# Rescheduling of the Gram matmuls, gather pacing and the last tiles in a semaphore-synchronised DLRM tower kernel

A Trainium2 kernel in raw Bass, reviewed for correctness before it was run.

## The reference

~~~python
import numpy as np
import jax
import jax.numpy as jnp
def _softmax(x, axis=-1):
    return jax.nn.softmax(x, axis=axis)
def _gelu(x):
    return jax.nn.gelu(x, approximate=True)
def _silu(x):
    return jax.nn.silu(x)
def _sigmoid(x):
    return jax.nn.sigmoid(x)
def _layernorm(x, axis=-1, eps=1e-05):
    m = jnp.mean(x, axis=axis, keepdims=True)
    v = jnp.var(x, axis=axis, keepdims=True)
    return (x - m) / jnp.sqrt(v + eps)
def _scatter_add(tgt, idx, src, axis=0):
    return tgt.at[idx].add(src)
def _segment_sum(src, seg, n):
    return jax.ops.segment_sum(src, seg, n)
kernel_name = 'mk_dlrm_tower_d1_rec_r8_55f27a'
def setup_inputs(seed: int=0):
    np.random.seed(seed)
    _w = jnp.asarray
    def _rec_inputs():
        import jax
        import jax.numpy as jnp
        _tk = jax.random.key(seed)
        ids = jnp.stack([jax.random.randint(jax.random.fold_in(_tk, 200 + f), (2048,), 0, v, jnp.int32) for f, v in enumerate([1000, 1000, 12500, 1000, 1250, 125000, 1250, 12500, 1000, 1250, 12500, 1000, 12500, 1000, 1250, 1000, 1250, 12500, 1000, 12500, 1000, 1250, 12500, 1250, 1000, 1000])], axis=1)
        tbl_0 = 0.05 * jax.random.normal(jax.random.fold_in(_tk, 500 + 0), (1000, 128), jnp.float32)
        tbl_1 = 0.05 * jax.random.normal(jax.random.fold_in(_tk, 500 + 1), (1000, 128), jnp.float32)
        tbl_2 = 0.05 * jax.random.normal(jax.random.fold_in(_tk, 500 + 2), (12500, 128), jnp.float32)
        tbl_3 = 0.05 * jax.random.normal(jax.random.fold_in(_tk, 500 + 3), (1000, 128), jnp.float32)
        tbl_4 = 0.05 * jax.random.normal(jax.random.fold_in(_tk, 500 + 4), (1250, 128), jnp.float32)
        tbl_5 = 0.05 * jax.random.normal(jax.random.fold_in(_tk, 500 + 5), (125000, 128), jnp.float32)
        tbl_6 = 0.05 * jax.random.normal(jax.random.fold_in(_tk, 500 + 6), (1250, 128), jnp.float32)
        tbl_7 = 0.05 * jax.random.normal(jax.random.fold_in(_tk, 500 + 7), (12500, 128), jnp.float32)
        tbl_8 = 0.05 * jax.random.normal(jax.random.fold_in(_tk, 500 + 8), (1000, 128), jnp.float32)
        tbl_9 = 0.05 * jax.random.normal(jax.random.fold_in(_tk, 500 + 9), (1250, 128), jnp.float32)
        tbl_10 = 0.05 * jax.random.normal(jax.random.fold_in(_tk, 500 + 10), (12500, 128), jnp.float32)
        tbl_11 = 0.05 * jax.random.normal(jax.random.fold_in(_tk, 500 + 11), (1000, 128), jnp.float32)
        tbl_12 = 0.05 * jax.random.normal(jax.random.fold_in(_tk, 500 + 12), (12500, 128), jnp.float32)
        tbl_13 = 0.05 * jax.random.normal(jax.random.fold_in(_tk, 500 + 13), (1000, 128), jnp.float32)
        tbl_14 = 0.05 * jax.random.normal(jax.random.fold_in(_tk, 500 + 14), (1250, 128), jnp.float32)
        tbl_15 = 0.05 * jax.random.normal(jax.random.fold_in(_tk, 500 + 15), (1000, 128), jnp.float32)
        tbl_16 = 0.05 * jax.random.normal(jax.random.fold_in(_tk, 500 + 16), (1250, 128), jnp.float32)
        tbl_17 = 0.05 * jax.random.normal(jax.random.fold_in(_tk, 500 + 17), (12500, 128), jnp.float32)
        tbl_18 = 0.05 * jax.random.normal(jax.random.fold_in(_tk, 500 + 18), (1000, 128), jnp.float32)
        tbl_19 = 0.05 * jax.random.normal(jax.random.fold_in(_tk, 500 + 19), (12500, 128), jnp.float32)
        tbl_20 = 0.05 * jax.random.normal(jax.random.fold_in(_tk, 500 + 20), (1000, 128), jnp.float32)
        tbl_21 = 0.05 * jax.random.normal(jax.random.fold_in(_tk, 500 + 21), (1250, 128), jnp.float32)
        tbl_22 = 0.05 * jax.random.normal(jax.random.fold_in(_tk, 500 + 22), (12500, 128), jnp.float32)
        tbl_23 = 0.05 * jax.random.normal(jax.random.fold_in(_tk, 500 + 23), (1250, 128), jnp.float32)
        tbl_24 = 0.05 * jax.random.normal(jax.random.fold_in(_tk, 500 + 24), (1000, 128), jnp.float32)
        tbl_25 = 0.05 * jax.random.normal(jax.random.fold_in(_tk, 500 + 25), (1000, 128), jnp.float32)
        _rk = jax.random.fold_in(_tk, 7)
        r_dense_proj = -0.000520686 + 1.00062 * jax.random.normal(jax.random.fold_in(_rk, 101), (2048, 128), jnp.float32)
        W_top1 = 0.0405887 * jax.random.normal(jax.random.fold_in(_tk, 801), (607, 512), jnp.float32)
        W_top2 = 0.0441942 * jax.random.normal(jax.random.fold_in(_tk, 802), (512, 256), jnp.float32)
        W_top3 = 0.0625 * jax.random.normal(jax.random.fold_in(_tk, 803), (256, 1), jnp.float32)
        b_top1 = jnp.zeros((512,), jnp.float32)
        b_top2 = jnp.zeros((256,), jnp.float32)
        return (r_dense_proj, ids, tbl_0, tbl_1, tbl_2, tbl_3, tbl_4, tbl_5, tbl_6, tbl_7, tbl_8, tbl_9, tbl_10, tbl_11, tbl_12, tbl_13, tbl_14, tbl_15, tbl_16, tbl_17, tbl_18, tbl_19, tbl_20, tbl_21, tbl_22, tbl_23, tbl_24, tbl_25, W_top1, b_top1, W_top2, b_top2, W_top3)
    r_dense_proj, ids, tbl_0, tbl_1, tbl_2, tbl_3, tbl_4, tbl_5, tbl_6, tbl_7, tbl_8, tbl_9, tbl_10, tbl_11, tbl_12, tbl_13, tbl_14, tbl_15, tbl_16, tbl_17, tbl_18, tbl_19, tbl_20, tbl_21, tbl_22, tbl_23, tbl_24, tbl_25, W_top1, b_top1, W_top2, b_top2, W_top3 = _rec_inputs()
    def _L0_rec_setup():
        import jax, jax.numpy as jnp
        import numpy as np
        key = jax.random.key(seed)
        k1, k2 = jax.random.split(key)
        B, N_SPARSE, D = (2048, 26, 128)
        dense_proj = jax.random.normal(k1, (B, D), dtype=jnp.float32)
        sparse_embs = jax.random.normal(k2, (B, N_SPARSE, D), dtype=jnp.float32)
        return {'dense_proj': dense_proj, 'sparse_embs': sparse_embs}
    _L0_rec_all = _L0_rec_setup()
    _L0_rec_in = {k: v for k, v in _L0_rec_all.items() if k in ()}
    del _L0_rec_all
    return {'r_dense_proj': r_dense_proj, 'ids': ids, 'tbl_0': tbl_0, 'tbl_1': tbl_1, 'tbl_2': tbl_2, 'tbl_3': tbl_3, 'tbl_4': tbl_4, 'tbl_5': tbl_5, 'tbl_6': tbl_6, 'tbl_7': tbl_7, 'tbl_8': tbl_8, 'tbl_9': tbl_9, 'tbl_10': tbl_10, 'tbl_11': tbl_11, 'tbl_12': tbl_12, 'tbl_13': tbl_13, 'tbl_14': tbl_14, 'tbl_15': tbl_15, 'tbl_16': tbl_16, 'tbl_17': tbl_17, 'tbl_18': tbl_18, 'tbl_19': tbl_19, 'tbl_20': tbl_20, 'tbl_21': tbl_21, 'tbl_22': tbl_22, 'tbl_23': tbl_23, 'tbl_24': tbl_24, 'tbl_25': tbl_25, 'W_top1': W_top1, 'b_top1': b_top1, 'W_top2': W_top2, 'b_top2': b_top2, 'W_top3': W_top3}
def reference(r_dense_proj, ids, tbl_0, tbl_1, tbl_2, tbl_3, tbl_4, tbl_5, tbl_6, tbl_7, tbl_8, tbl_9, tbl_10, tbl_11, tbl_12, tbl_13, tbl_14, tbl_15, tbl_16, tbl_17, tbl_18, tbl_19, tbl_20, tbl_21, tbl_22, tbl_23, tbl_24, tbl_25, W_top1, b_top1, W_top2, b_top2, W_top3):
    import jax
    import jax.numpy as jnp
    def _L0_rec_ref(dense_proj, sparse_embs):
        import jax, jax.numpy as jnp
        import numpy as np
        all_vecs = jnp.concatenate([dense_proj[:, None, :], sparse_embs], axis=1)
        n = all_vecs.shape[1]
        interactions = jnp.einsum('bnd,bmd->bnm', all_vecs, all_vecs)
        rows, cols = np.triu_indices(n, k=1)
        interact_flat = interactions[:, rows, cols]
        return jnp.concatenate([dense_proj, interact_flat], axis=1)
    e = jnp.stack([tbl_0[ids[:, 0]], tbl_1[ids[:, 1]], tbl_2[ids[:, 2]], tbl_3[ids[:, 3]], tbl_4[ids[:, 4]], tbl_5[ids[:, 5]], tbl_6[ids[:, 6]], tbl_7[ids[:, 7]], tbl_8[ids[:, 8]], tbl_9[ids[:, 9]], tbl_10[ids[:, 10]], tbl_11[ids[:, 11]], tbl_12[ids[:, 12]], tbl_13[ids[:, 13]], tbl_14[ids[:, 14]], tbl_15[ids[:, 15]], tbl_16[ids[:, 16]], tbl_17[ids[:, 17]], tbl_18[ids[:, 18]], tbl_19[ids[:, 19]], tbl_20[ids[:, 20]], tbl_21[ids[:, 21]], tbl_22[ids[:, 22]], tbl_23[ids[:, 23]], tbl_24[ids[:, 24]], tbl_25[ids[:, 25]]], axis=1)
    z = _L0_rec_ref(r_dense_proj, e)
    z = z.reshape(z.shape[0], -1)
    h = jnp.concatenate([z, r_dense_proj], axis=1)
    h = jnp.maximum(h @ W_top1 + b_top1, 0.0)
    h = jnp.maximum(h @ W_top2 + b_top2, 0.0)
    y = h @ W_top3
    return y
_drawn_inputs = setup_inputs
def setup_inputs(seed=0):
    import zlib
    import numpy as np
    out = dict(_drawn_inputs(seed))
    spreads = {'b_top1': (0.0, 0.1), 'b_top2': (0.0, 0.1)}
    factors = {}
    for name, (base, spread) in spreads.items():
        noise = np.random.default_rng([zlib.crc32(name.encode()), seed]).standard_normal(out[name].shape)
        drawn = base * np.exp(spread * noise) if base else spread * noise
        out[name] = jnp.asarray(drawn.astype(out[name].dtype))
    for name, factor in factors.items():
        out[name] = (out[name] * factor).astype(out[name].dtype)
    return out
~~~

## The kernel before

This version passed the check below.

~~~python
from contextlib import ExitStack
import numpy as np
import concourse.bass as bass
from concourse import mybir
F32 = mybir.dt.float32
F32R = mybir.dt.float32r
I32 = mybir.dt.int32
ACT = mybir.ActivationFunctionType
ALU = mybir.AluOpType
P = 128
D = 128
TABLES = 26
VECS = TABLES + 1
LOOKUPS = 10
LOOK_ROWS = 1000
LOOK_K = 125
LOOK_CH = LOOK_ROWS // LOOK_K
UNIT_CH = LOOK_CH // 2
LOAD_K = LOOK_K // 16 * 16
RAWS = 4
SLOTS = 5
HALF_UNITS = LOOKUPS // 2
GATHERS = TABLES - LOOKUPS
ROWS = GATHERS
ROW = 28
HALF = ROW // 2
FOLD = HALF - 1
QUAD = 32
PAIRS = VECS * (VECS - 1) // 2
CHUNKS = 3
CHUNK = PAIRS // CHUNKS
GROUP = 4
GROUPS = GATHERS // GROUP
HALF_GATHERS = GATHERS // 2
HALF_GROUPS = HALF_GATHERS // GROUP
DUOS = LOOKUPS // 2
DUO_BANK = (2, 0, 1, 0, 1)
DUO_BACK = (5, 3, 3, 2, 2)
EARLY = 4
PARTS = 4
GRAM_PARTS = tuple(QUAD * n // PARTS for n in range(PARTS + 1))
H1, H2 = 512, 256
Y_PARTS = P // QUAD
def pair_rows(fields):
    vector = [0] + [1 + f for f in fields]
    rows = []
    for i in range(FOLD):
        for p in range(VECS):
            a, b = (p, i + HALF) if p < i + HALF else (i, p - FOLD)
            a, b = sorted((vector[a], vector[b]))
            rows.append(a * VECS - a * (a + 1) // 2 + b - a - 1)
    return np.array(rows)
def build(nc, dense_rows, ids, look_ids, tables, look_tables, w1_dense, w1_pairs, b1, w2, b2, w3,
          fold_mask, identity, row_numbers, out):
    batch = dense_rows.shape[1]
    tiles = batch // P
    pairs = tiles // 2
    assert tiles % 2 == 0 and pairs >= 3 and len(tables) == GATHERS and GROUPS == 4
    PAIR = 2 * P
    with ExitStack() as ctx:
        def sb(name, shape, dt=F32):
            return ctx.enter_context(nc.sbuf_tensor(name, shape, dt))
        def psum(name, shape):
            return ctx.enter_context(nc.psum_tensor(name, shape, F32))
        def sem(name):
            return ctx.enter_context(nc.semaphore(name))
        ids_sb = sb("ids_sb", [P, tiles, GATHERS], I32)
        vecs = [sb(f"vecs{j}", [P, ROWS, D]) for j in range(2)]
        vecs_both = sb("vecs_T", [D, 2, P, ROW])
        vecs_T = [vecs_both[:, j, :, :] for j in range(2)]
        raw = [sb(f"raw{k}", [P, LOOK_CH * D]) for k in range(RAWS)]
        look_hi = sb("look_hi", [LOOK_K, LOOKUPS, LOOK_CH, D], F32R)
        look_lo = sb("look_lo", [LOOK_K, LOOKUPS, LOOK_CH, D], F32R)
        assert LOOKUPS % 2 == 0 and LOOKUPS % SLOTS == 0
        STEP_IDS = LOOKUPS // 2
        step_ids = [sb(f"step_ids{a}", [P, STEP_IDS, PAIR], I32) for a in range(2)]
        onehot = sb("onehot", [LOOK_K, SLOTS, UNIT_CH, PAIR], F32R)
        looked = sb("looked", [D, LOOKUPS, PAIR])
        row_no = sb("row_no", [P, LOOK_CH])
        gram_rows = sb("gram_rows", [P, 2, FOLD, QUAD])
        pair_rows_sb = sb("pair_rows_sb", [P, PAIRS])
        block_ip = pair_rows_sb[:, :].rearrange("p (i m) -> p i m", i=FOLD)
        dense_new = sb("dense_new", [D, PAIR])
        dense_T = sb("dense_T", [D, PAIR])
        pairs_T = sb("pairs_T", [P, CHUNKS, PAIR])
        h1_T = raw[3][:, 0:H1 // P * PAIR].rearrange("p (c b) -> p c b", c=H1 // P)
        h2_T = raw[0][:, 0:H2 // P * PAIR].rearrange("p (c b) -> p c b", c=H2 // P)
        y_rows = raw[1][:, 0:PAIR // Y_PARTS]
        w1_sb = sb("w1_sb", [P, 1 + CHUNKS, H1])
        w2_sb = sb("w2_sb", [P, H1 // P, H2])
        b2_sb = sb("b2_sb", [P, H2 // P])
        w3_sb = sb("w3_sb", [P, H2 // P, QUAD])
        ident = sb("ident", [P, P])
        mask = sb("mask", [P, FOLD, FOLD], I32)
        look_odd = psum("look_odd", [D, 512])
        vec_act = [psum(f"vec_act{j}", [P, GROUP, P]) for j in range(2)]
        gram = psum("gram", [P, QUAD, QUAD])
        small = psum("small", [P, 512])
        hid1 = psum("hid1", [P, 2, PAIR])
        look_bank = psum("look_ps", [D, 512])
        hid1_bank = hid1[:, :, :].rearrange("p o b -> p (o b)")
        look_ps = [look_bank[:, :], look_odd[:, :], hid1_bank]
        pairs_ps = small[:, 0:CHUNKS * P].rearrange("p (c b) -> p c b", c=CHUNKS)
        hid2 = hid1
        y_ps = small[:, 0:PAIR // Y_PARTS]
        pairs_end = look_bank[:, 0:CHUNKS * P].rearrange("p (c b) -> p c b", c=CHUNKS)
        gram_banks = gram[:, :, :].rearrange("p g n -> p (g n)")
        vec_banks = [bank[:, :, :].rearrange("p v b -> p (v b)") for bank in vec_act]
        hid1_end = [look_bank[:, 0:PAIR], gram_banks[:, 0:PAIR], gram_banks[:, 512:512 + PAIR], vec_banks[0][:, 0:PAIR]]
        hid2_end = [small[:, 0:PAIR], vec_banks[1][:, 0:PAIR]]
        y_ends = [hid1[:, 0, 0:PAIR // Y_PARTS], look_odd[:, 0:PAIR // Y_PARTS]]
        def raw_table(f):
            return raw[f % RAWS][0:LOOK_K, :].rearrange("p (c d) -> p c d", c=LOOK_CH)
        w1_dense_raw = raw[LOOKUPS % RAWS][:, 0:2 * H1].rearrange("p (c n) -> p c n", c=2)
        ids_in = sem("ids_in")
        dense_new_in, dense_in = sem("dense_new_in"), sem("dense_in")
        gathered = [[sem(f"gathered{j}_{h}") for h in range(2)] for j in range(2)]
        first_ids_in = sem("first_ids_in")
        step_ids_in = [sem(f"step_ids_in{a}") for a in range(2)]
        table_in = [sem(f"table_in{n}") for n in range(LOOKUPS)]
        table_high, table_split = sem("table_high"), sem("table_split")
        w1_dense_in = sem("w1_dense_in")
        onehot_made, onehot_used, looked_up = sem("onehot_made"), sem("onehot_used"), sem("looked_up")
        early_merged, late_merged = sem("early_merged"), sem("late_merged")
        gather_begun, fold_begun = sem("gather_begun"), sem("fold_begun")
        gram_half0, gram_half1 = sem("gram_half0"), sem("gram_half1")
        ident_in, weights_in, mask_in, row_no_in = sem("ident_in"), sem("weights_in"), sem("mask_in"), sem("row_no_in")
        dve_set, w1d_summed = sem("dve_set"), sem("w1d_summed")
        turned, copied = sem("turned"), sem("copied")
        dense_placed = sem("dense_placed")
        gram_ready, gram_turned = sem("gram_ready"), sem("gram_turned")
        half_turned, half_copied, folded = sem("half_turned"), sem("half_copied"), sem("folded")
        pairs_ready, pairs_copied = sem("pairs_ready"), sem("pairs_copied")
        h1_ready, h1_copied = sem("h1_ready"), sem("h1_copied")
        h2_ready, h2_copied = sem("h2_ready"), sem("h2_copied")
        y_ready, y_copied, y_out = sem("y_ready"), sem("y_copied"), sem("y_out")
        def at(n):
            return bass.ds(n * P, P)
        def positive(n):
            return not isinstance(n, int) or n > 0
        FIRST_TURN, SECOND_TURN = 4, 4
        def q_bank(j, q):
            return q % 2
        def units(a):
            return [(i, (a * LOOKUPS + i) // 2, (a * LOOKUPS + i) % 2) for i in range(LOOKUPS)]
        with nc.Block() as block:
            @block.sync
            def _(sp):
                def load_dense_new(pair):
                    if positive(pair):
                        sp.wait_ge(dense_placed, 2 * pair)
                    sp.dma_start(dense_new[:, :], dense_rows[:, bass.ds(pair * PAIR, PAIR)]).then_inc(dense_new_in, 16)
                def load_dense(pair):
                    if positive(pair):
                        sp.wait_ge(h1_ready, 2 * pair)
                    sp.dma_start(dense_T[:, :], dense_rows[:, bass.ds(pair * PAIR, PAIR)]).then_inc(dense_in, 16)
                def load_step(s, a, pair, tables=slice(0, STEP_IDS), loaded=None):
                    if positive(s - 1):
                        sp.wait_ge(onehot_made, LOOKUPS * (s - 1))
                    count = (tables.stop - tables.start) * PAIR
                    src = look_ids[a, bass.ds(pair * STEP_IDS * PAIR + tables.start * PAIR, count)]
                    sp.dma_start(step_ids[a][:, tables, :].rearrange("p f b -> p (f b)"),
                                 src.unsqueeze(0).broadcast_to([P, count])).then_inc(loaded or step_ids_in[a], 16)
                def load_table(f):
                    if f >= RAWS:
                        sp.wait_ge(table_split, f - RAWS + 1)
                    src = look_tables[f].rearrange("(p c) d -> p c d", c=LOOK_CH)
                    for rows in (slice(0, LOAD_K), slice(LOAD_K, LOOK_K)):
                        sp.dma_start(raw_table(f)[rows], src[rows]).then_inc(table_in[f], 16)
                def load_weight(dst, src):
                    sp.dma_start(dst, src).then_inc(weights_in, 16)
                sp.dma_start(ids_sb[:, :, :], ids).then_inc(ids_in, 16)
                sp.dma_start(row_no[:, :], row_numbers).then_inc(row_no_in, 16)
                load_step(0, 0, 0, slice(0, 1), first_ids_in)
                load_table(0)
                load_step(0, 0, 0, slice(1, STEP_IDS))
                load_table(1)
                sp.dma_start(ident[:, :], identity).then_inc(ident_in, 16)
                load_dense_new(0)
                load_table(2)
                load_step(1, 1, 0)
                load_table(3)
                for f in range(4, LOOKUPS):
                    load_table(f)
                load_dense(0)
                load_step(2, 0, 1)
                sp.dma_start(mask[:, :, :].rearrange("p i q -> p (i q)"), fold_mask).then_inc(mask_in, 16)
                load_weight(b2_sb[:, :], b2)
                load_weight(w3_sb[:, :, :].rearrange("p c n -> p (c n)"), w3)
                load_weight(w1_sb[0:CHUNK, 1:3, :], w1_pairs[0:2 * CHUNK, :].rearrange("(c k) n -> k c n", k=CHUNK))
                load_weight(w1_sb[0:CHUNK, 3, :], w1_pairs[2 * CHUNK:3 * CHUNK, :])
                load_weight(w1_sb[CHUNK:CHUNK + 1, 3, :], b1)
                load_weight(w2_sb[:, :, :], w2.rearrange("(c k) n -> k c n", k=P))
                sp.wait_ge(table_split, LOOKUPS - RAWS + 1)
                sp.dma_start(w1_dense_raw, w1_dense.rearrange("(c k) n -> k c n", k=D)).then_inc(w1_dense_in, 16)
                load_step(3, 1, 1)
                load_dense_new(1)
                with sp.Fori(2, pairs) as r:
                    load_step(2 * r, 0, r)
                    load_step(2 * r + 1, 1, r)
                    load_dense(r - 1)
                    load_dense_new(r)
                load_dense(pairs - 1)
                sp.wait_ge(y_out, 16 * (pairs + 1))
            @block.gpsimd
            def _(pool):
                def gather(t):
                    j = t % 2
                    if t >= 2:
                        pool.wait_ge(turned, GROUPS * (t - 1))
                        if t >= 3:
                            pool.wait_ge(gram_half1, t - 2)
                        pool.sem_inc(gather_begun, 1)
                    for k in range(GATHERS):
                        if k % HALF_GATHERS == 0 and t < 2 and t + k > 0:
                            pool.wait_ge(onehot_used, SLOTS * (2 * t + k // HALF_GATHERS))
                            pool.sem_inc(gather_begun, 1)
                        if k == HALF_GATHERS and t >= 2:
                            pool.wait_ge(gram_half0, t - 1)
                            pool.sem_inc(gather_begun, 1)
                        nc.gpsimd.indirect_dma_start(
                            out=vecs[j][:, k, :], out_offset=None, in_=tables[k],
                            in_offset=bass.IndirectOffsetOnAxis(ap=ids_sb[:, t, k:k + 1], axis=0),
                        ).then_inc(gathered[j][k // HALF_GATHERS], 16)
                pool.wait_ge(ids_in, 16)
                for t in range(tiles):
                    gather(t)
            @block.tensor
            def _(pe):
                def turn_group(t, j, q):
                    n = GROUPS * t + q
                    if positive(n - 1):
                        pe.wait_ge(copied, n - 1)
                    for v in range(GROUP):
                        last = nc.tensor.transpose(vec_act[q_bank(j, q)][:, v, :], vecs[j][:, q * GROUP + v, :],
                                                   ident[:, :])
                    last.then_inc(turned, 1)
                def rows_in(j, pair, half):
                    pe.wait_ge(gathered[j][half], 16 * HALF_GATHERS * (pair + 1))
                def turn_half(t, j, pair, half):
                    rows_in(j, pair, half)
                    for q in range(HALF_GROUPS) if half == 0 else range(HALF_GROUPS, GROUPS):
                        turn_group(t, j, q)
                def look_up(s, a, pair, i):
                    _, f, half = units(a)[i]
                    duo = f // 2
                    bank = look_ps[DUO_BANK[duo]][:, f % 2 * PAIR:(f % 2 + 1) * PAIR]
                    if isinstance(pair, int) and pair == 0 and half == 0:
                        pe.wait_ge(table_split, f + 1)
                    pe.wait_ge(onehot_made, LOOKUPS * s + i + 1)
                    if half == 0 and f % 2 == 0 and positive(DUOS * pair + duo + 1 - DUO_BACK[duo]):
                        pe.wait_ge(looked_up, DUOS * pair + duo + 1 - DUO_BACK[duo])
                    if half == 0 and f == 0 and positive(pair - 2):
                        pe.wait_ge(h2_copied, pair - 1)
                    for c in range(UNIT_CH):
                        ch = half * UNIT_CH + c
                        nc.tensor.matmul(bank, look_hi[:, f, ch, :], onehot[:, i % SLOTS, c, :],
                                         start=ch == 0, stop=False)
                        last = nc.tensor.matmul(bank, look_lo[:, f, ch, :], onehot[:, i % SLOTS, c, :],
                                                start=False, stop=ch == LOOK_CH - 1)
                    last.then_inc(onehot_used, 1)
                def pairs_out(t, j, pair, bank=pairs_ps):
                    pe.wait_ge(folded, t + 1)
                    if positive(t):
                        pe.wait_ge(pairs_copied, t)
                    if j == 0 and positive(pair - 1):
                        pe.wait_ge(y_copied, pair)
                    for c in range(CHUNKS):
                        last = nc.tensor.transpose(
                            bank[0:CHUNK, c, :],
                            pair_rows_sb[:, c * CHUNK:(c + 1) * CHUNK], ident[:, :])
                    last.then_inc(pairs_ready, 1)
                def layer1_operands(o):
                    cols = slice(o * P, (o + 1) * P)
                    operands = [(w1_sb[:, 0, cols], dense_T[:, :])]
                    for c in range(CHUNKS):
                        k = CHUNK + (c == CHUNKS - 1)
                        operands.append((w1_sb[0:k, 1 + c, cols], pairs_T[0:k, c, :]))
                    return operands
                def layer2_operand(o, c):
                    return w2_sb[:, c, o * P:(o + 1) * P], h1_T[:, c, :]
                def layer1(m, half, look=True):
                    if half == 0:
                        pe.wait_ge(pairs_copied, 2 * m + 2)
                        pe.wait_ge(dense_in, 16 * (m + 1))
                        if positive(m):
                            pe.wait_ge(h2_copied, m + 1)
                        if look:
                            pe.wait_ge(looked_up, DUOS * (m + 2) + 1)
                    if half == 1:
                        pe.wait_ge(h1_copied, 2 * m + 1)
                    for o in range(2):
                        for c, operand in enumerate(layer1_operands(2 * half + o)):
                            last = nc.tensor.matmul(hid1[:, o, :], *operand, start=c == 0, stop=c == CHUNKS)
                    last.then_inc(h1_ready, 1)
                def layer2(m):
                    pe.wait_ge(h1_copied, 2 * m + 2)
                    for o in range(H2 // P):
                        for c in range(H1 // P):
                            last = nc.tensor.matmul(hid2[:, o, :], *layer2_operand(o, c),
                                                    start=c == 0, stop=c == H1 // P - 1)
                    last.then_inc(h2_ready, 1)
                def layer3_parts(bank):
                    for c in range(H2 // P):
                        for g in range(Y_PARTS):
                            last = nc.tensor.matmul(bank[g * QUAD:(g + 1) * QUAD, :], w3_sb[:, c, :],
                                                    h2_T[:, c, g * PAIR // Y_PARTS:(g + 1) * PAIR // Y_PARTS],
                                                    start=c == 0, stop=c == H2 // P - 1)
                    return last
                def layer3(m, bank=y_ps):
                    pe.wait_ge(h2_copied, m + 2)
                    if bank is y_ps:
                        pe.wait_ge(pairs_copied, 2 * m + 3)
                    layer3_parts(bank).then_inc(y_ready, 1)
                def gram_part(j, part):
                    for g in range(GRAM_PARTS[part], GRAM_PARTS[part + 1]):
                        for s in range(P // QUAD):
                            v = vecs_T[j][:, s * QUAD + g, :]
                            last = nc.tensor.matmul(
                                gram[s * QUAD:s * QUAD + VECS, g, 0:2 * FOLD], v[:, 0:VECS],
                                v.rearrange("d (h n) -> d h n", h=2)[:, :, 0:FOLD], start=True, stop=True)
                    return last
                def wait_for_vecs(t, j, pair):
                    pe.wait_ge(copied, GROUPS * (t + 1))
                    pe.wait_ge(dense_placed, t + 1)
                    if j == 0:
                        pe.wait_ge(looked_up, DUOS * (pair + 1))
                        if positive(pair):
                            pe.wait_ge(early_merged, pair)
                    elif positive(pair):
                        pe.wait_ge(late_merged, 2 * pair)
                    if positive(t):
                        pe.wait_ge(gram_turned, t)
                def gram_first(t, j, pair):
                    wait_for_vecs(t, j, pair)
                    gram_part(j, 0).then_inc(gram_half0, 1)
                    gram_part(j, 1)
                def gram_second(j):
                    gram_part(j, 2).then_inc(gram_half1, 1)
                    gram_part(j, 3).then_inc(gram_ready, 1)
                def tile(t, j, pair, first=False, mlp=True, look=True):
                    n, k, ahead = t + 1, 1 - j, pair + j
                    def unit(i):
                        if look:
                            look_up(t + 2, j, pair + 1, i)
                    if mlp and j == 1:
                        layer1(pair - 1, 1)
                    rows_in(k, ahead, 0)
                    unit(0)
                    turn_group(n, k, 0)
                    unit(1)
                    turn_group(n, k, 1)
                    if not first:
                        pairs_out(t - 1, j, pair)
                    unit(2)
                    unit(3)
                    unit(4)
                    gram_first(t, j, pair)
                    if mlp and j == 1:
                        layer2(pair - 1)
                    unit(5)
                    rows_in(k, ahead, 1)
                    turn_group(n, k, 2)
                    unit(6)
                    turn_group(n, k, 3)
                    unit(7)
                    if mlp and j == 0:
                        layer1(pair - 1, 0, look)
                    unit(8)
                    unit(9)
                    gram_second(j)
                    if mlp and j == 1:
                        layer3(pair - 1)
                pe.wait_ge(ident_in, 16)
                pe.wait_ge(dve_set, 3)
                for i in range(LOOKUPS):
                    if i == FIRST_TURN:
                        turn_half(0, 0, 0, 0)
                    look_up(0, 0, 0, i)
                for i in range(LOOKUPS):
                    if i == SECOND_TURN:
                        turn_half(0, 0, 0, 1)
                    look_up(1, 1, 0, i)
                tile(0, 0, 0, first=True, mlp=False)
                tile(1, 1, 0, mlp=False)
                pe.wait_ge(w1d_summed, 1)
                pe.wait_ge(weights_in, 6 * 16)
                with pe.Fori(1, pairs - 1) as r:
                    tile(2 * r, 0, r)
                    tile(2 * r + 1, 1, r)
                last = tiles - 1
                tile(last - 1, 0, pairs - 1, look=False)
                layer1(pairs - 2, 1)
                gram_first(last, 1, pairs - 1)
                gram_second(1)
                pairs_out(last - 1, 1, pairs - 1, bank=pairs_end)
                layer2(pairs - 2)
                pairs_out(last, 1, pairs)
                pe.wait_ge(dense_in, 16 * pairs)
                pe.wait_ge(gram_turned, tiles)
                pe.wait_ge(pairs_copied, last)
                end_ops = [layer1_operands(o) for o in range(H1 // P)]
                for o in range(H1 // P):
                    nc.tensor.matmul(hid1_end[o], *end_ops[o][0], start=True, stop=False)
                layer3(pairs - 2, y_ends[0])
                pe.wait_ge(pairs_copied, tiles)
                for o in range(H1 // P):
                    for c in range(1, 1 + CHUNKS):
                        end = nc.tensor.matmul(hid1_end[o], *end_ops[o][c], start=False, stop=c == CHUNKS)
                    end.then_inc(h1_ready, 1)
                pe.wait_ge(y_copied, pairs)
                for c, o in ((0, 0), (0, 1), (1, 0), (1, 1), (2, 0), (3, 0), (2, 1), (3, 1)):
                    if o == 0:
                        pe.wait_ge(h1_copied, 2 * (pairs - 1) + c + 1)
                    end = nc.tensor.matmul(hid2_end[o], *layer2_operand(o, c), start=c == 0, stop=c == H1 // P - 1)
                    if c == H1 // P - 1:
                        end.then_inc(h2_ready, 1)
                pe.wait_ge(h2_copied, pairs + 2)
                layer3_parts(y_ends[1]).then_inc(y_ready, 1)
            def copy_group(engine_copy, bank, j, q):
                lo = 1 + q * GROUP
                return engine_copy(vecs_T[j][:, :, lo:lo + GROUP], bank[:, :, :].rearrange("d v b -> d b v"))
            @block.vector
            def _(dve):
                def turn(t):
                    dve.wait_ge(gram_ready, t + 1)
                    nc.vector.transpose(gram_rows[:, :, :, :].rearrange("p h n m -> p (h n m)"),
                                        gram[:, :, 0:2 * FOLD].rearrange("p g n -> p n g")).then_inc(gram_turned, 1)
                    dve.wait_ge(gram_turned, t + 1)
                    if positive(t):
                        dve.wait_ge(pairs_ready, t)
                    nc.vector.tensor_copy(block_ip, gram_rows[:, 1, :, 0:VECS]).then_inc(half_copied, 1)
                    dve.wait_ge(half_copied, t + 1)
                    dve.sem_inc(fold_begun, 1)
                    nc.vector.copy_predicated(block_ip[:, :, HALF:VECS], mask[:, :, :],
                                              gram_rows[:, 0, :, 1:HALF]).then_inc(folded, 1)
                def make_unit(s, a, i, f, half):
                    if positive(LOOKUPS * s + i + 1 - SLOTS):
                        dve.wait_ge(onehot_used, LOOKUPS * s + i + 1 - SLOTS)
                    for c in range(UNIT_CH):
                        ch = half * UNIT_CH + c
                        last = nc.vector.tensor_scalar(
                            onehot[:, i % SLOTS, c, :], step_ids[a][0:LOOK_K, f - a * LOOKUPS // 2, :],
                            row_no[0:LOOK_K, ch:ch + 1], None, ALU.is_equal)
                    last.then_inc(onehot_made, 1)
                def take_low(f):
                    dve.wait_ge(table_high, f + 1)
                    nc.vector.tensor_tensor(look_lo[:, f, :, :], raw_table(f), look_hi[:, f, :, :].bitcast(F32),
                                            ALU.subtract).then_inc(table_split, 1)
                def tile(t, j, pair, first=False, look=True):
                    made = units(j)
                    def unit(i):
                        if look:
                            make_unit(t + 2, j, *made[i])
                    if look:
                        dve.wait_ge(step_ids_in[j], 16 * (pair + 2))
                    for i in range(HALF_UNITS):
                        unit(i)
                    if not first:
                        turn(t - 1)
                    for i in range(HALF_UNITS, LOOKUPS):
                        unit(i)
                nc.vector.memset(gram[:, 0:16, :], 0.0).then_inc(dve_set, 1)
                nc.vector.memset(gram[:, 16:32, :], 0.0).then_inc(dve_set, 1)
                nc.vector.memset(pairs_T[96:P, CHUNKS - 1, :], 1.0).then_inc(dve_set, 1)
                dve.wait_ge(row_no_in, 16)
                dve.wait_ge(first_ids_in, 16)
                for s in range(2):
                    for i, f, half in units(s):
                        if i == 2 * (1 - s):
                            dve.wait_ge(step_ids_in[s], 16)
                        make_unit(s, s, i, f, half)
                        if half == 1:
                            take_low(f)
                tile(0, 0, 0, first=True)
                dve.wait_ge(mask_in, 16)
                tile(1, 1, 0)
                dve.wait_ge(w1_dense_in, 16)
                nc.vector.tensor_tensor(w1_sb[:, 0, :], w1_dense_raw[:, 0, :], w1_dense_raw[:, 1, :],
                                        ALU.add).then_inc(w1d_summed, 1)
                with dve.Fori(1, pairs - 1) as r:
                    tile(2 * r, 0, r)
                    tile(2 * r + 1, 1, r)
                last = tiles - 1
                turn(last - 2)
                turn(last - 1)
                def turn_half(h):
                    return nc.vector.transpose(gram_rows[:, h, :, :].rearrange("p n m -> p (n m)"),
                                               gram[:, :, h * FOLD:(h + 1) * FOLD].rearrange("p g n -> p n g"))
                dve.wait_ge(gram_ready, tiles)
                dve.wait_ge(folded, last)
                turn_half(1).then_inc(half_turned, 1)
                turn_half(0).then_inc(gram_turned, 1)
                dve.wait_ge(gram_turned, tiles)
                dve.wait_ge(half_copied, tiles)
                dve.sem_inc(fold_begun, 1)
                nc.vector.copy_predicated(block_ip[:, :, HALF:VECS], mask[:, :, :],
                                          gram_rows[:, 0, :, 1:HALF]).then_inc(folded, 1)
            @block.scalar
            def _(act):
                def copy(t, j, q):
                    act.wait_ge(turned, GROUPS * t + q + 1)
                    copy_group(nc.scalar.copy, vec_act[q_bank(j, q)], j, q).then_inc(copied, 1)
                def place_dense(t, j, pair):
                    act.wait_ge(dense_new_in, 16 * (pair + 1))
                    nc.scalar.copy(vecs_T[j][:, :, 0], dense_new[:, j * P:(j + 1) * P]).then_inc(dense_placed, 1)
                def copy_pairs(t, j, bank=pairs_ps):
                    act.wait_ge(pairs_ready, t + 1)
                    nc.scalar.copy(pairs_T[0:CHUNK, :, j * P:(j + 1) * P], bank[0:CHUNK, :, :]).then_inc(pairs_copied, 1)
                def relu1(m, half):
                    act.wait_ge(h1_ready, 2 * m + half + 1)
                    nc.scalar.activation(h1_T[:, 2 * half:2 * half + 2, :], hid1[:, :, :], ACT.Relu).then_inc(h1_copied, 1)
                def relu2(m):
                    act.wait_ge(h2_ready, m + 1)
                    nc.scalar.activation(h2_T[:, 0, :], hid2[:, 0, :], ACT.Relu, bias=b2_sb[:, 0:1])
                    nc.scalar.activation(h2_T[:, 1, :], hid2[:, 1, :], ACT.Relu,
                                         bias=b2_sb[:, 1:2]).then_inc(h2_copied, 1)
                def result(m, bank=y_ps):
                    act.wait_ge(y_ready, m + 1)
                    act.wait_ge(y_out, 16 * (m + 1))
                    nc.scalar.copy(y_rows, bank).then_inc(y_copied, 1)
                    act.wait_ge(y_copied, m + 2)
                    act.dma_start(out[bass.ds(m * Y_PARTS, Y_PARTS), :], y_rows[0:P:QUAD, :]).then_inc(y_out, 16)
                def take_looked(s, a, pair, i):
                    _, f, half = units(a)[i]
                    if half == 0 or f % 2 == 0:
                        return
                    duo, lo = f // 2, f - 1
                    bank = look_ps[DUO_BANK[duo]]
                    tables = bank.rearrange("d (v j b) -> d v j b", v=2, j=2)
                    act.wait_ge(onehot_used, LOOKUPS * s + i + 1)
                    if isinstance(pair, int) and pair == 0:
                        nc.scalar.copy(vecs_both[:, :, :, 1 + ROWS + lo:1 + ROWS + f + 1].rearrange("d j b v -> d v j b"),
                                       tables).then_inc(looked_up, 1)
                    elif f < EARLY:
                        if f == 1 and positive(pair - 1):
                            act.wait_ge(early_merged, pair - 1)
                            act.wait_ge(late_merged, 2 * pair - 3)
                        nc.scalar.copy(looked[:, lo:f + 1, :].rearrange("d v b -> d (v b)"), bank).then_inc(looked_up, 1)
                    else:
                        if f == EARLY + 1 and positive(pair - 1):
                            act.wait_ge(late_merged, 2 * (pair - 1))
                        nc.scalar.copy(vecs_T[0][:, :, 1 + ROWS + lo:1 + ROWS + f + 1].rearrange("d b v -> d v b"),
                                       tables[:, :, 0, :])
                        nc.scalar.copy(looked[:, lo:f + 1, P:PAIR], tables[:, :, 1, :]).then_inc(looked_up, 1)
                def merge(j, pair, early):
                    fs = slice(0, EARLY) if early else slice(EARLY, LOOKUPS)
                    act.wait_ge(looked_up, DUOS * pair + fs.stop // 2)
                    done = early_merged if j == 0 else late_merged
                    nc.scalar.copy(vecs_T[j][:, :, 1 + ROWS + fs.start:1 + ROWS + fs.stop].rearrange("d b v -> d v b"),
                                   looked[:, fs, j * P:(j + 1) * P]).then_inc(done, 1)
                def tile(t, j, pair, first=False, mlp=True, look=True):
                    n, k = t + 1, 1 - j
                    def unit(i):
                        if look:
                            take_looked(t + 2, j, pair + 1, i)
                    if mlp and j == 1:
                        relu1(pair - 1, 1)
                    copy(n, k, 0)
                    copy(n, k, 1)
                    if not first:
                        copy_pairs(t - 1, 1 - j)
                    place_dense(n, k, pair + j)
                    if j == 0 and not first:
                        merge(1, pair, True)
                    if j == 1:
                        merge(0, pair + 1, True)
                    unit(1)
                    unit(3)
                    copy(n, k, 2)
                    unit(5)
                    copy(n, k, 3)
                    if j == 0 and not first:
                        merge(1, pair, False)
                    unit(7)
                    if mlp and j == 0:
                        relu1(pair - 1, 0)
                    if mlp and j == 1:
                        relu2(pair - 1)
                    unit(9)
                    if mlp and j == 1:
                        result(pair - 1)
                def take_high(f):
                    act.wait_ge(table_in[f], 2 * 16)
                    nc.scalar.copy(look_hi[:, f, :, :], raw_table(f)).then_inc(table_high, 1)
                act.sem_inc(y_out, 16)
                act.sem_inc(h2_copied, 1)
                act.sem_inc(y_copied, 1)
                ahead = LOOKUPS // 2
                for k in range(ahead):
                    take_high(k)
                for s in range(2):
                    for i, f, half in units(s):
                        if s == 0 and i == FIRST_TURN:
                            for q in range(HALF_GROUPS):
                                copy(0, 0, q)
                            place_dense(0, 0, 0)
                        if s == 1 and i == SECOND_TURN:
                            for q in range(HALF_GROUPS, GROUPS):
                                copy(0, 0, q)
                        take_looked(s, s, 0, i)
                        if half == 1 and f + ahead < LOOKUPS:
                            take_high(f + ahead)
                tile(0, 0, 0, first=True, mlp=False)
                act.wait_ge(dve_set, 3)
                act.wait_ge(weights_in, 6 * 16)
                tile(1, 1, 0, mlp=False)
                with act.Fori(1, pairs - 1) as r:
                    tile(2 * r, 0, r)
                    tile(2 * r + 1, 1, r)
                last = tiles - 1
                tile(last - 1, 0, pairs - 1, look=False)
                relu1(pairs - 2, 1)
                copy_pairs(last - 1, 0, pairs_end)
                act.wait_ge(half_turned, 1)
                act.wait_ge(pairs_ready, last)
                nc.scalar.copy(block_ip, gram_rows[:, 1, :, 0:VECS]).then_inc(half_copied, 1)
                relu2(pairs - 2)
                copy_pairs(last, 1)
                result(pairs - 2, y_ends[0])
                for o in range(H1 // P):
                    act.wait_ge(h1_ready, 2 * (pairs - 1) + o + 1)
                    nc.scalar.activation(h1_T[:, o, :], hid1_end[o], ACT.Relu).then_inc(h1_copied, 1)
                for o in range(H2 // P):
                    act.wait_ge(h2_ready, pairs - 1 + o + 1)
                    nc.scalar.activation(h2_T[:, o, :], hid2_end[o], ACT.Relu, bias=b2_sb[:, o:o + 1]).then_inc(h2_copied, 1)
                result(pairs - 1, y_ends[1])
def kernel(**inputs):
    import concourse.bacc as bacc
    from concourse.bass_utils import run_bass_kernel_spmd
    nc = bacc.Bacc("TRN2", target_bir_lowering=False, num_devices=1)
    w1 = np.asarray(inputs["W_top1"])
    dense = np.ascontiguousarray(np.asarray(inputs["r_dense_proj"]).T)
    ids = np.asarray(inputs["ids"])
    small = [f for f in range(TABLES) if inputs[f"tbl_{f}"].shape[0] == LOOK_ROWS][:LOOKUPS]
    large = [f for f in range(TABLES) if f not in small]
    arrays = {
        "dense": dense,
        "ids": np.ascontiguousarray(ids[:, large].reshape(-1, P, GATHERS).transpose(1, 0, 2)),
        "look_ids": np.ascontiguousarray(ids[:, small].T.reshape(2, LOOKUPS // 2, -1, 2 * P).transpose(0, 2, 1, 3)
                                         .reshape(2, -1)),
        "w1_dense": np.ascontiguousarray(np.concatenate([w1[0:D], w1[D + PAIRS:]], axis=0)),
        "w1_pairs": np.ascontiguousarray(w1[D:D + PAIRS][pair_rows(large + small)]),
        "b1": np.ascontiguousarray(np.asarray(inputs["b_top1"]).reshape(1, H1)),
        "w2": np.ascontiguousarray(inputs["W_top2"]),
        "b2": np.ascontiguousarray(np.asarray(inputs["b_top2"]).reshape(H2 // P, P).T),
        "w3": np.ascontiguousarray(np.pad(np.asarray(inputs["W_top3"]).reshape(H2 // P, P).T[:, :, None],
                                          ((0, 0), (0, 0), (0, QUAD - 1))).reshape(P, -1)),
        "fold_mask": np.ascontiguousarray(np.broadcast_to(
            np.triu(np.ones((FOLD, FOLD), np.int32)).reshape(1, -1), (P, FOLD * FOLD))),
        "identity": np.eye(P, dtype=np.float32),
        "row_numbers": np.arange(P * LOOK_CH, dtype=np.float32).reshape(P, LOOK_CH),
    }
    for f in range(TABLES):
        arrays[f"tbl_{f}"] = np.ascontiguousarray(inputs[f"tbl_{f}"])
    ap = {name: nc.dram_tensor(name, a.shape, mybir.dt.from_np(a.dtype), kind="ExternalInput").ap()
          for name, a in arrays.items()}
    out = nc.dram_tensor("y", (dense.shape[1] * Y_PARTS // (2 * P), 2 * P // Y_PARTS), F32, kind="ExternalOutput").ap()
    build(nc, ap["dense"], ap["ids"], ap["look_ids"], [ap[f"tbl_{f}"] for f in large],
          [ap[f"tbl_{f}"] for f in small], ap["w1_dense"], ap["w1_pairs"], ap["b1"], ap["w2"], ap["b2"],
          ap["w3"], ap["fold_mask"], ap["identity"], ap["row_numbers"], out)
    r = run_bass_kernel_spmd(nc, [arrays], core_ids=[0])
    return np.ascontiguousarray(r.results[0]["y"]).reshape(dense.shape[1], 1)
~~~

## The change

The change issues each tile's Gram matmuls as one block, `gram_all`, placed late in the tile after lookup unit 8, instead of in two halves. Gathers for the first two tiles then start as soon as the ids arrive, and later gathers are paced once per tile by `turned` and `gram_half1`. The last even tile is written out by hand on TensorE and ScalarE, so its Gram starts straight after the loop and the remaining transposes and MLP work follow. VectorE gains a wait on `folded` before its last full turn, and the identity wait moves to the first transpose.

~~~diff
--- before.py
+++ after.py
@@ -25,8 +25,9 @@
 ROW = 28
 HALF = ROW // 2
 FOLD = HALF - 1
 QUAD = 32
+Y_PARTS = P // QUAD
 PAIRS = VECS * (VECS - 1) // 2
 CHUNKS = 3
 CHUNK = PAIRS // CHUNKS
 GROUP = 4
@@ -39,9 +40,8 @@
 EARLY = 4
 PARTS = 4
 GRAM_PARTS = tuple(QUAD * n // PARTS for n in range(PARTS + 1))
 H1, H2 = 512, 256
-Y_PARTS = P // QUAD
 def pair_rows(fields):
     vector = [0] + [1 + f for f in fields]
     rows = []
     for i in range(FOLD):
@@ -122,9 +122,9 @@
         w1_dense_in = sem("w1_dense_in")
         onehot_made, onehot_used, looked_up = sem("onehot_made"), sem("onehot_used"), sem("looked_up")
         early_merged, late_merged = sem("early_merged"), sem("late_merged")
         gather_begun, fold_begun = sem("gather_begun"), sem("fold_begun")
-        gram_half0, gram_half1 = sem("gram_half0"), sem("gram_half1")
+        gram_half1 = sem("gram_half1")
         ident_in, weights_in, mask_in, row_no_in = sem("ident_in"), sem("weights_in"), sem("mask_in"), sem("row_no_in")
         dve_set, w1d_summed = sem("dve_set"), sem("w1d_summed")
         turned, copied = sem("turned"), sem("copied")
         dense_placed = sem("dense_placed")
@@ -211,14 +211,8 @@
                         if t >= 3:
                             pool.wait_ge(gram_half1, t - 2)
                         pool.sem_inc(gather_begun, 1)
                     for k in range(GATHERS):
-                        if k % HALF_GATHERS == 0 and t < 2 and t + k > 0:
-                            pool.wait_ge(onehot_used, SLOTS * (2 * t + k // HALF_GATHERS))
-                            pool.sem_inc(gather_begun, 1)
-                        if k == HALF_GATHERS and t >= 2:
-                            pool.wait_ge(gram_half0, t - 1)
-                            pool.sem_inc(gather_begun, 1)
                         nc.gpsimd.indirect_dma_start(
                             out=vecs[j][:, k, :], out_offset=None, in_=tables[k],
                             in_offset=bass.IndirectOffsetOnAxis(ap=ids_sb[:, t, k:k + 1], axis=0),
                         ).then_inc(gathered[j][k // HALF_GATHERS], 16)
@@ -330,13 +324,12 @@
                     elif positive(pair):
                         pe.wait_ge(late_merged, 2 * pair)
                     if positive(t):
                         pe.wait_ge(gram_turned, t)
-                def gram_first(t, j, pair):
+                def gram_all(t, j, pair):
                     wait_for_vecs(t, j, pair)
-                    gram_part(j, 0).then_inc(gram_half0, 1)
+                    gram_part(j, 0)
                     gram_part(j, 1)
-                def gram_second(j):
                     gram_part(j, 2).then_inc(gram_half1, 1)
                     gram_part(j, 3).then_inc(gram_ready, 1)
                 def tile(t, j, pair, first=False, mlp=True, look=True):
                     n, k, ahead = t + 1, 1 - j, pair + j
@@ -354,9 +347,8 @@
                         pairs_out(t - 1, j, pair)
                     unit(2)
                     unit(3)
                     unit(4)
-                    gram_first(t, j, pair)
                     if mlp and j == 1:
                         layer2(pair - 1)
                     unit(5)
                     rows_in(k, ahead, 1)
@@ -364,18 +356,18 @@
                     unit(6)
                     turn_group(n, k, 3)
                     unit(7)
                     if mlp and j == 0:
-                        layer1(pair - 1, 0, look)
+                        layer1(pair - 1, 0)
                     unit(8)
-                    unit(9)
-                    gram_second(j)
+                    gram_all(t, j, pair)
                     if mlp and j == 1:
                         layer3(pair - 1)
-                pe.wait_ge(ident_in, 16)
+                    unit(9)
                 pe.wait_ge(dve_set, 3)
                 for i in range(LOOKUPS):
                     if i == FIRST_TURN:
+                        pe.wait_ge(ident_in, 16)
                         turn_half(0, 0, 0, 0)
                     look_up(0, 0, 0, i)
                 for i in range(LOOKUPS):
                     if i == SECOND_TURN:
@@ -388,12 +380,15 @@
                 with pe.Fori(1, pairs - 1) as r:
                     tile(2 * r, 0, r)
                     tile(2 * r + 1, 1, r)
                 last = tiles - 1
-                tile(last - 1, 0, pairs - 1, look=False)
+                gram_all(last - 1, 0, pairs - 1)
+                pairs_out(last - 2, 0, pairs - 1)
+                layer1(pairs - 2, 0, look=False)
+                turn_half(last, 1, pairs - 1, 0)
+                turn_half(last, 1, pairs - 1, 1)
                 layer1(pairs - 2, 1)
-                gram_first(last, 1, pairs - 1)
-                gram_second(1)
+                gram_all(last, 1, pairs - 1)
                 pairs_out(last - 1, 1, pairs - 1, bank=pairs_end)
                 layer2(pairs - 2)
                 pairs_out(last, 1, pairs)
                 pe.wait_ge(dense_in, 16 * pairs)
@@ -482,8 +477,9 @@
                     tile(2 * r, 0, r)
                     tile(2 * r + 1, 1, r)
                 last = tiles - 1
                 turn(last - 2)
+                dve.wait_ge(folded, last - 1)
                 turn(last - 1)
                 def turn_half(h):
                     return nc.vector.transpose(gram_rows[:, h, :, :].rearrange("p n m -> p (n m)"),
                                                gram[:, :, h * FOLD:(h + 1) * FOLD].rearrange("p g n -> p n g"))
@@ -608,9 +604,15 @@
                 with act.Fori(1, pairs - 1) as r:
                     tile(2 * r, 0, r)
                     tile(2 * r + 1, 1, r)
                 last = tiles - 1
-                tile(last - 1, 0, pairs - 1, look=False)
+                copy_pairs(last - 2, 1)
+                merge(1, pairs - 1, True)
+                merge(1, pairs - 1, False)
+                place_dense(last, 1, pairs - 1)
+                relu1(pairs - 2, 0)
+                for q in range(GROUPS):
+                    copy(last, 1, q)
                 relu1(pairs - 2, 1)
                 copy_pairs(last - 1, 0, pairs_end)
                 act.wait_ge(half_turned, 1)
                 act.wait_ge(pairs_ready, last)
~~~

## The check

The check is the build for the chip, then a run in the instruction-level simulator with its race detector on. The run must end, and the outputs must be finite and agree with the reference within bounds. The ways it can end:

A. it passes
B. a data race: two accesses to the same memory (SBUF, PSUM or DRAM) that nothing orders, a PSUM bank conflict among them
C. a semaphore race: a wait that different increments can meet, or an increment or clear that is not ordered with a wait and can change what the wait sees
D. deadlock or hang: instructions wait on each other for ever, whether the build finds the cycle, the simulator stops, or the run times out
E. NaN or inf turns up in an output or on the way
F. wrong values: finite, but they differ from the reference by more than the check allows
G. a read of memory that was never written or still holds another tile's data, or an access out of bounds
H. the build refuses the kernel: no space, an operand or instruction that the hardware rules do not allow, or a check of the builder such as low-precision accumulation
I. the chip stops the program with an error

## The review, before the run

Counts below use 16 tiles, 8 pairs and `last` = 15.

**Gather buffers.** `vecs[j]` is rewritten by gather t only after `pool.wait_ge(turned, GROUPS * (t - 1))`, so all four groups of tile t-2 have been transposed. The removed `onehot_used` and `gram_half0` waits only paced the queue; gathers 0 and 1 write fresh buffers. Each `gathered[j][h]` still gets 8×16 per tile. The increments for tile t+2 start after both waits for tile t have passed, so no wait can be met by the wrong DMA. Gather t needs `gram_half1` ≥ t-2, which is the Gram of tile t-3, and its rows are used in tile t-1. There is no cycle.

**`vecs_T` reuse in the loop.** Gram t reads `vecs_T[j]`. The first ScalarE write for tile t+2 follows `act.wait_ge(turned, ...)` on a transpose that TensorE issues in tile t+1, after gram t. `place_dense`, the merges and the direct `take_looked` copies come after that copy in ScalarE order. Safe.

**Loop deadlock.** Gram t needs `gram_turned` ≥ t from `turn(t-1)`, which sits between VectorE units 4 and 5. VectorE unit 4 needs `onehot_used` for unit 9 of the previous tile. That unit now follows `gram_all(t-1)` and `layer3`, and neither depends on VectorE's tile t. `layer3` needs `relu2`, which ScalarE issues before its own unit 9. No cycle.

**PSUM.** Units 8 and 9 are two halves of one accumulation in `look_odd`. `gram_all` and `layer3` now run between them, but they write `gram` and `small`. The Trainium skill's PSUM page says a starting matmul clears written-bits only in its own bank and quadrants, so the open sum survives. `layer3` still waits for `pairs_copied` ≥ 2m+3 before overwriting `small`. `layer1` in the loop still waits for duo 0 to leave `hid1`.

**`gram_rows`, least trusted.** `turn(t)` overwrites `gram_rows`, which `copy_predicated` of `turn(t-1)` reads. In the loop, `gram_ready` ≥ t+1 implies `folded` ≥ t, because `pairs_out(t-1)` precedes `gram_all(t)` on TensorE. In the tail, `gram_all(14)` now precedes `pairs_out(13)`, so that implication is lost. The new `dve.wait_ge(folded, last - 1)` restores it. The value is 14, exactly the folds done by turns 0 to 13, so it is neither short nor unreachable. `turn(14)` also waits `pairs_ready` ≥ 14 before rewriting `block_ip`. The final `turn_half` keeps its wait for `folded` ≥ 15.

**Tail, ScalarE.** The merges into `vecs_T[1]` now precede the copies that used to order them after gram 13. `copy_pairs(last - 2, 1)` comes first and waits `pairs_ready` ≥ 14. TensorE raises that after gram 13 and gram 14, so the merges are ordered.

**Tail counts.**
- Gram 14 needs `copied` 60, `dense_placed` 15, `looked_up` 40, `early_merged` 7 and `gram_turned` 14. The loop and `turn(13)` supply them all.
- Gram 15 needs `copied` 64, `dense_placed` 16, `late_merged` 14 and `gram_turned` 15. The hand-written copies, placement, two merges and `turn(14)` supply the remainder.
- `pairs_out(13)` needs `folded` 14, `pairs_copied` 13 and `y_copied` 7. All arrive without gram 15.
- `layer1(6, 0)` needs `pairs_copied` 14, then `relu1(6, 0)` runs before the four copies, matching TensorE's order. `layer1(6, 1)` needs `h1_copied` 13.
- `copy_pairs(14)` rewrites half of `pairs_T` only after `relu1(6, 1)` saw `h1_ready` 14, so layer 1 has finished reading.
- `pairs_end` uses `look_bank`, whose last lookup was drained at `looked_up` 39, which gram 14's wait for 40 covers.

**Small items.** `ident` is waited for before the first transpose, and lookups do not use it. `Y_PARTS` is still defined after `QUAD`. No use of `gram_half0`, `gram_first` or `gram_second` remains. Shapes, layouts and arithmetic are unchanged, so values should match the previous version.

The remaining doubts are an ordering that the old Gram position supplied silently, and the burst of 32 early gathers. At 128 rows each, that burst is about 4,096 row transfers to buffers not yet in use.

Chances: A 88%, B 5%, C 1%, D 3%, E 0.5%, F 1%, G 0.5%, H 0.5%, I 0.5%.

Forecast: A

## The result

The version passed the check. It also gave the right result on a Trainium2 chip.

## An earlier try

An earlier version of this change failed with a data race:

~~~text
RaceCondition: Single-core race (core 0)
WRITE(gram_rows) without proper synchronization with prior op READ(gram_rows) which is DVE instruction #696, but this WRITE is only synchronized with DVE instructions through #695.
Prior Instruction I-3134 : DVE CopyPredicated out=[dt.float32@pair_rows_sb_set+14:[[351, 128], [27, 13], [1, 13]]] in=[dt.int32@mask_set:[[169, 128], [1, 169]], dt.float32@gram_rows_set+1:[[832, 128], [32, 13], [1, 13]]]  update:S[folded]++1
Current Instruction I-3136 : DVE StreamTranspose wait:S[gram_ready]>=15 out=[dt.float32@gram_rows_set:[[832, 128], [1, 832]]] in=[dt.float32@gram_set:[[1024, 128], [1, 26], [32, 32]]]  update:S[gram_turned]++1
~~~

From that version to this one:

~~~diff
--- before.py
+++ after.py
@@ -478,6 +478,7 @@
                     tile(2 * r + 1, 1, r)
                 last = tiles - 1
                 turn(last - 2)
+                dve.wait_ge(folded, last - 1)
                 turn(last - 1)
                 def turn_half(h):
                     return nc.vector.transpose(gram_rows[:, h, :, :].rearrange("p n m -> p (n m)"),
~~~

## Which parts matter

Each of these was run through the same check:

- the change without its part at lines 43 to 126 (from `Y_PARTS = P // QUAD`) of the kernel before: passed the check

## Why

**The overwrite of `gram_rows` is the place the runs decide.** Each `turn(t)` begins with a transpose that writes `gram_rows`, and ends with `nc.vector.copy_predicated`, which reads it. There are 16 tiles, so `last` is 15.

Inside the loop TensorE issues `pairs_out(t - 1, j, pair)` before `gram_all(t, j, pair)`. The first holds TensorE at `pe.wait_ge(folded, t + 1)`, where `t` is its own argument, so in the loop's numbering it asks for a count of t. When VectorE sees `gram_ready` reach t+1, the fold of `turn(t-1)` has therefore finished.

The hand-written tail swaps that order: `gram_all(last - 1, 0, pairs - 1)` comes before `pairs_out(last - 2, 0, pairs - 1)`. `gram_ready` can then reach 15 while the fold of tile 13 is still reading. The earlier try failed there: a `StreamTranspose` with `wait:S[gram_ready]>=15` writes `gram_rows` without synchronization with a `CopyPredicated` that reads it. `turn(14)` also waits for `pairs_ready`, but only after its transpose, which is too late.

One added line, `dve.wait_ge(folded, last - 1)`, separates the failing and passing versions. It asks for 14, the number of folds made by turns 0 to 13. By count, 13 would already be met by `turn(12)` and leave the race. A value of 15 would hold VectorE ahead of the fold that supplies it. Neither is run.

**Lookup counts in the tail.** `looked_up` ends at 8 × 5 = 40. `layer1(pairs - 2, 0, look=False)` skips a wait for 5 × 8 + 1 = 41, which nothing could supply. Leaving the default there would hang; not run.

**Tail supplies.** Gram 14 needs `gram_turned` 14, which comes from `turn(last - 2)`. `pairs_out(13)` then needs `folded` 14 from the same turn, and `y_copied` 7. The latter is one initial increment plus six results from the loop. None of these needs gram 15.

**The late lookup.** On TensorE `layer3(pair - 1)` now precedes `unit(9)`. `layer3` waits for `h2_copied`. On ScalarE `relu2(pair - 1)` precedes `unit(9)`, so the increment comes first. With ScalarE's two lines swapped, ScalarE would wait for a lookup queued behind `layer3`, and `layer3` for ScalarE's `relu2`; not run.

**`vecs_T` reuse.** In the loop the first ScalarE write for the next tile on the same buffer waits for `turned` from a later TensorE transpose, which follows the Gram that read the buffer. In the tail, the merges into `vecs_T[1]` follow `copy_pairs(last - 2, 1)`. Its `pairs_ready` increment is issued after grams 13 and 14. ScalarE's last `unit(9)` in the loop had already waited for a lookup issued after gram 13.

**Gathers.** A rewrite of `vecs[j]` still waits for `turned` of all four groups of the tile two back. The removed waits guarded no access to these buffers.

**The part left out.** Without the part at lines 43 to 126 the change still passes. That part holds the removal of `Y_PARTS` from its old place and of the semaphore `gram_half0`, which nothing uses after the change, so it carries no ordering.

**Not settled.** No other single wait was removed and run, so the remaining arguments rest on the code and on the pass of the whole. No timings are shown, so any gain in speed is unknown.

## On a chip

This version also gave the right result on a Trainium2 chip, so what stays open is timing that one successful result does not exercise. The two early gather tiles now issue 32 gathers with no pacing, and the Trainium skill's page "Debugging Trainium Hangs" lists too many descriptors on the Pool queue as a cause of hangs. The stated chip result gives no sign of that here.

## The review in hindsight

The forecast was right. The deciding step was the `gram_rows` paragraph, which the review marked as least trusted. It saw that `pairs_out(t-1)` before `gram_all(t)` carried the order in the loop, that the tail reverses the two, and that the new wait for 14 restores it. The earlier try's race message names the same buffer, the `CopyPredicated` that reads it, and a transpose that writes it after waiting for `gram_ready` 15.

One argument is right but names only part of the ordering. For the tail merges into `vecs_T[1]` the review credits only `copy_pairs(last - 2, 1)`. ScalarE's last loop `unit(9)` already waits for a TensorE lookup issued after gram 13, and `result` waits for `y_ready` from a `layer3` issued after it too. The conclusion stands, with more margin than was claimed.

## What to carry to other kernels

When work is reordered on one engine, list every ordering that the old position gave to other engines through a semaphore's place in program order. Here a Gram moved ahead of `pairs_out` took away an implied wait on `folded`, and in the earlier try two VectorE instructions over one buffer became a race. Pay most attention to hand-written last trips, where the loop's order may no longer hold. Check that a repairing wait asks for a count that cannot be reached until the earlier access is done, that this count can be reached without the work behind the wait, and that the wait stands before the access it guards.
